# A change to a kernel

A Trainium2 kernel in Tile for eight cores. Each change is traced through the code before it is run; then its result is given, and at the end why.

## The inputs

From the reference program:

~~~python
kernel_name = 'mk_perceiver_d1_seqx_r2_a6c956'
~~~

The reference program's inputs, by name, type and shape, before any split over the cores:

~~~text
x: bfloat16 [8, 64, 512]
ctx_1024: bfloat16 [8, 1601, 512]
L0_xattn_Wq: bfloat16 [512, 512]
L0_xattn_bq: bfloat16 [512]
L0_xattn_Wk: bfloat16 [512, 512]
L0_xattn_bk: bfloat16 [512]
L0_xattn_Wv: bfloat16 [512, 512]
L0_xattn_bv: bfloat16 [512]
L0_xattn_ln_gamma: bfloat16 [512]
L0_xattn_ln_beta: bfloat16 [512]
L0_attn_q_weight: bfloat16 [512, 16, 32]
L0_attn_v_weight: bfloat16 [512, 16, 32]
L0_attn_out_w: bfloat16 [512, 512]
L0_attn_out_b: bfloat16 [512]
L0_ffn_w_q: bfloat16 [512, 512]
L0_ffn_w_k: bfloat16 [512, 512]
L0_ffn_w_gate: bfloat16 [512, 64]
L0_ffn_value_experts: bfloat16 [8, 8, 512, 64]
L0_ffn_output_experts: bfloat16 [8, 8, 64, 512]
~~~

## The kernel

This version passes the check below.

~~~python
import math
import concourse.bass as bass
from concourse import mybir
F = mybir.dt.float32
B = mybir.dt.bfloat16
R = mybir.dt.float32r
ALU = mybir.AluOpType
ACT = mybir.ActivationFunctionType
X = mybir.AxisListType.X
ALL = [list(range(8))]
EPS = 1e-5
def input_shard_spec():
    ax = ("core_a", "core_b", "hbm")
    return {
        "x": (ax, None, None),
        "ctx_1024": (ax, None, None),
        "L0_ffn_w_q": (None, ax),
        "L0_ffn_w_k": (None, ax),
        "L0_ffn_value_experts": (None, ax, None, None),
        "L0_ffn_output_experts": (None, ax, None, None),
    }
def kernel(tc, ins, outs):
    nc = tc.nc
    out = outs[0]
    v, s, g, te = nc.vector, nc.scalar, nc.gpsimd, nc.tensor
    with tc.sbuf_pool(name="sb", bufs=1) as sb, tc.psum_pool(name="ps", bufs=8) as pp:
        uid = [0]
        def T(shape, dt, name, tag=None):
            return sb.tile(shape, dt, name=name, tag=tag or name)
        def P(shape=None, dt=F):
            uid[0] += 1
            return pp.tile(shape or [128, 512], dt, name="ps%d" % uid[0], tag="ps")
        s.preload_act_table_set("natural_log_exp_and_others")
        ctx = ins["ctx_1024"][0]
        pieces = [1, 1, 3, 4, 3]
        ct = []
        ctt = []
        base = 0
        x_sb = T([64, 512], B, "x_sb")
        main = ctx[0:1536, :].rearrange("(p n) d -> p n d", n=12)
        for i, n in enumerate(pieces):
            if n == 1:
                c_ = T([128, 513], B, "ct%d" % i)
                v.memset(c_[:, 512:513], 1.0)
                ctt.append((c_[:, 0:512], main[:, base, :]))
                ct.append(c_[:])
            else:
                c_ = T([128, n, 513], B, "ct%d" % i)
                v.memset(c_[:, :, 512:513], 1.0)
                ctt.append((c_[:, :, 0:512], main[:, base : base + n, :]))
                ct += [c_[:, k, :] for k in range(n)]
            base += n
        ctail = T([65, 513], B, "ctail")
        v.memset(ctail[:, 512:513], 1.0)
        ct.append(ctail[:])
        wz = T([128, 512], B, "wz")
        v.memset(wz[:], 0.0)
        def load_ct(i):
            (s if i == 1 else nc.sync).dma_start(out=ctt[i][0], in_=ctt[i][1])
        def load_w(name, dst):
            nc.sync.dma_start(out=dst, in_=ins[name].rearrange("(n p) d -> p n d", p=128))
        def load_wT(name):
            w = T([128, 4, 512], B, name + "_T")
            nc.sync.dma_start_transpose(out=w[:], in_=ins[name][:])
            return w
        for i in range(5):
            load_ct(i)
        s.dma_start(out=x_sb[:], in_=ins["x"][0])
        s.dma_start(out=ctail[:, 0:512], in_=ctx[1536:1601, :])
        wv_t = load_wT("L0_xattn_Wv")
        wk_t = load_wT("L0_xattn_Wk")
        wq_t = load_wT("L0_xattn_Wq")
        bqk = T([4, 128], B, "bqk")
        s.dma_start(out=bqk[:], in_=ins["L0_xattn_bq"].rearrange("(c p) -> c p", p=128))
        def bload(name, n):
            t = T([n, 512], B, name)
            nc.sync.dma_start(out=t[:], in_=ins[name][:].partition_broadcast(n))
            return t
        bv_b = bload("L0_xattn_bv", 128)
        bk_b = bload("L0_xattn_bk", 128)
        ow_t = load_wT("L0_attn_out_w")
        gam = bload("L0_xattn_ln_gamma", 64)
        bet = bload("L0_xattn_ln_beta", 64)
        qw = T([128, 4, 512], B, "qw")
        nc.sync.dma_start(out=qw[:], in_=ins["L0_attn_q_weight"].rearrange("(n p) h d -> p n (h d)", p=128))
        vw = T([128, 4, 512], B, "vw")
        nc.sync.dma_start(out=vw[:], in_=ins["L0_attn_v_weight"].rearrange("(n p) h d -> p n (h d)", p=128))
        ob = bload("L0_attn_out_b", 64)
        wg_n = T([128, 4, 64], B, "wg_n")
        load_w("L0_ffn_w_gate", wg_n[:])
        fw = T([128, 4, 128], B, "fw")
        load_w("L0_ffn_w_q", fw[:, :, 0:64])
        load_w("L0_ffn_w_k", fw[:, :, 64:128])
        ve = T([128, 4, 8, 64], B, "ve")
        for c in range(4):
            nc.sync.dma_start(
                out=ve[:, c],
                in_=ins["L0_ffn_value_experts"].rearrange("e o (c p) k -> c p (e o) k", p=128)[c],
            )
        oe = T([128, 4, 512], B, "oe")
        nc.sync.dma_start(
            out=oe[:], in_=ins["L0_ffn_output_experts"].rearrange("(c e) o k d -> (e o k) c d", e=2)
        )
        idf = T([128, 128], F, "idf")
        g.memset(idf[:], 0.0)
        g.affine_select(out=idf[:], in_=idf[:], compare_op=ALU.not_equal, fill=1.0, base=0, pattern=[[-1, 128]], channel_multiplier=1)
        idb = T([128, 128], B, "idb")
        v.tensor_copy(idb[:], idf[:])
        idr = T([128, 128], R, "idr")
        g.tensor_copy(idr[:], idf[:])
        ones_b = T([128, 128], B, "ones_b")
        g.memset(ones_b[:], 1.0)
        tblf = T([64, 8], F, "tblf")
        g.iota(tblf[:], pattern=[[8, 8]], base=0, channel_multiplier=0, allow_small_or_imprecise_dtypes=True)
        hid = T([64, 1], F, "hid")
        pid = v.partition_id()
        v.tensor_copy(hid[:], tblf[:, bass.ds(pid, 1)])
        rowf = T([64, 8], F, "rowf")
        g.iota(rowf[:], pattern=[[-1, 8]], base=0, channel_multiplier=1, allow_small_or_imprecise_dtypes=True)
        selE = T([64, 8], B, "selE")
        v.tensor_scalar(selE[:], rowf[:], hid[:], None, op0=ALU.is_equal)
        selB = T([64, 8, 64], B, "selB")
        v.tensor_copy(selB[:], selE[:].unsqueeze(2).to_broadcast([64, 8, 64]))
        zt = T([128, 8, 16], F, "zt")
        g.memset(zt[:], 0.0)
        g.affine_select(out=zt[:], in_=zt[:], compare_op=ALU.not_equal, fill=1.0, base=0, pattern=[[-16, 8], [-1, 16]], channel_multiplier=1)
        zsel = T([128, 112], B, "zsel")
        g.memset(zsel[:], 0.0)
        v.tensor_reduce(zsel[:, 48:64], zt[:].rearrange("p r c -> p c r"), axis=X, op=ALU.max)
        pm = T([128, 16, 8], F, "pm")
        g.memset(pm[:], 0.0)
        g.affine_select(out=pm[:], in_=pm[:], compare_op=ALU.not_equal, fill=1.0, base=0, pattern=[[-8, 16], [-1, 8]], channel_multiplier=1)
        pmask = T([128, 8], F, "pmask")
        v.tensor_reduce(pmask[:], pm[:].rearrange("p r c -> p c r"), axis=X, op=ALU.max)
        v.tensor_scalar(pmask[:], pmask[:], -1.0, 30000.0, op0=ALU.add, op1=ALU.mult)
        cm = T([128, 64], F, "cm")
        g.memset(cm[:], 0.0)
        cmb = T([128, 64], B, "cmb")
        for u in range(2):
            g.affine_select(out=cm[64 * u : 64 * u + 64, :], in_=cm[64 * u : 64 * u + 64, :], compare_op=ALU.is_ge, fill=-1e30, base=0, pattern=[[-1, 64]], channel_multiplier=1)
        g.tensor_copy(cmb[:], cm[:])
        kvd = T([128, 4, 128], R, "kvd")
        bmask = T([128, 128], F, "bmask")
        g.memset(bmask[:], 0.0)
        for j in range(4):
            g.memset(bmask[32 * j : 32 * j + 32, 32 * j : 32 * j + 32], 1.0 / math.sqrt(32.0))
        mtd = T([128, 4, 128], R, "mtd")
        v.memset(mtd[:].bitcast(F), 0.0)
        q2x = T([128, 4, 4, 64], R, "q2x")
        v.memset(q2x[:].bitcast(F), 0.0)
        sqx = T([128, 4, 4, 64], R, "sqx")
        v.memset(sqx[:].bitcast(F), 0.0)
        bone = T([128, 4, 64], R, "bone")
        v.memset(bone[:].bitcast(F), 0.0)
        for j in range(4):
            g.memset(bone[32 * j : 32 * j + 32, j, :].bitcast(F), -0.5)
        onem = T([128, 128], R, "onem")
        g.memset(onem[:].bitcast(F), -1.0)
        cneg = T([128, 128], B, "cneg")
        g.memset(cneg[:], -1.0 / 512.0)
        atd = T([128, 4, 128], B, "atd")
        g.memset(atd[:], 0.0)
        epst = T([128, 1], F, "epst")
        v.memset(epst[:], EPS)
        def warm(p, trig, n):
            for _ in range(n):
                te.matmul(p, trig, wz[:], start=True, stop=True)
        aggr, first, rstd = [], [], []
        def ln_stats(src, nm, n=64):
            st = T([n, 6], F, nm + "_st")
            v.bn_stats(st[:], src)
            return ln_tail(st[:], nm, n)
        def ln_halves(src, nm, n=64):
            st = T([n, 2, 6], F, nm + "_st")
            for hf in range(2):
                v.bn_stats(st[:, hf, :], src[:, 256 * hf : 256 * hf + 256])
            return ln_tail(st[:].rearrange("p a b -> p (a b)"), nm, n)
        def ln_tail(st, nm, n):
            mv = T([n, 2], F, nm + "_mv")
            aggr.append(v.bn_aggr(mv[:], st))
            r2 = T([n, 1], F, nm + "_r2")
            first.append(s.activation(r2[:], mv[:, 1:2], ACT.Ln, bias=epst[:n, :]))
            rstd.append(s.activation(r2[:], r2[:], ACT.Exp, scale=-0.5))
            return mv, r2
        def transpose_rows(src, first, second, banks=None, heat=0):
            done = []
            for hf, use in ((0, first), (1, second)):
                p = banks[hf] if banks else P()
                if heat:
                    warm(p[:], wz[:, 0:128], heat)
                for c in range(2):
                    k = 128 * (2 * hf + c)
                    done.append(te.transpose(p[:, 64 * c : 64 * c + 64], src[:, k : k + 128], idf[:64, :64]))
                use(p[:, 0:128].rearrange("p (a b) -> p a b", a=2))
            return done
        def order(*ops):
            for a, b in zip(ops, ops[1:]):
                tc.add_manual_dep(
                    b.ins, a.ins.name, mybir.DependencyInfo(mybir.DependencyClass.NoSync, mybir.DependencyReason.DATA), reason="issue order"
                )
        def conv(nat, dst, engs):
            for c in range(4):
                engs[c](dst[:, c, :], nat[:, c, :])
        g0, g1, g2, g3 = P(), P(), P(), P()
        warm(g0[:], wz[:, 0:128], 4)
        def gram(i, b):
            C = ct[i]
            st, sp = i == 0, i == 12
            if b == 1:
                te.matmul(g1[:, 0:385], C[:, 128:256], C[:, 128:513], start=st, stop=sp)
            elif b == 0:
                te.matmul(g0[:], C[:, 0:128], C[:, 0:512], start=st, stop=sp)
                te.matmul(g1[:, 400:401], C[:, 0:128], C[:, 512:513], start=False, stop=sp, skip_group_check=True)
            elif b == 2:
                te.matmul(g2[:, 0:257], C[:, 256:384], C[:, 256:513], start=st, stop=sp)
            else:
                te.matmul(g3[:, 0:129], C[:, 384:512], C[:, 384:513], start=st, stop=sp)
        for i in range(9):
            for b in (1, 0, 2, 3):
                gram(i, b)
        for b in (0, 1, 2, 3):
            for i in range(9, 13):
                gram(i, b)
        wvT = T([128, 4, 512], R, "wvT")
        conv(wv_t, wvT, (v.tensor_copy, s.copy, g.tensor_copy, v.tensor_copy))
        wkT = T([128, 4, 512], R, "wkT")
        G = T([128, 4, 512], R, "G")
        sc = T([128, 4], F, "sc")
        def mirror(m):
            p = P([128, 4, 128])
            for k in range(m + 1, 4):
                te.matmul(p[:, k, :], G[:, m, 128 * k : 128 * k + 128], idr[:], start=True, stop=True)
            (v.tensor_copy if m == 1 else s.copy)(G[:, m + 1 : 4, 128 * m : 128 * m + 128], p[:, m + 1 : 4, :])
        v.tensor_copy(G[:, 0, :], g0[:])
        s.copy(G[:, 1, 128:512], g1[:, 0:384])
        v.tensor_copy(sc[:, 0:1], g1[:, 400:401])
        v.tensor_copy(sc[:, 1:2], g1[:, 384:385])
        v.tensor_copy(G[:, 2, 256:512], g2[:, 0:256])
        s.copy(G[:, 3, 384:512], g3[:, 0:128])
        v.tensor_copy(sc[:, 2:3], g2[:, 256:257])
        v.tensor_copy(sc[:, 3:4], g3[:, 128:129])
        mv0, r0 = ln_stats(x_sb[:], "ln0")
        xn = T([64, 512], F, "xn")
        v.tensor_scalar(xn[:], x_sb[:], mv0[:, 0:1], r0[:], op0=ALU.subtract, op1=ALU.mult)
        xh = T([64, 2, 512], R, "xh")
        g.tensor_copy(xh[:, 0, :], xn[:])
        g.tensor_tensor(xh[:, 1, :], xn[:], xh[:, 0, :].bitcast(F), op=ALU.subtract)
        xb = T([64, 512], F, "xb")
        g.tensor_tensor(xb[:], x_sb[:], bet[:], op=ALU.add)
        xnT = T([128, 4, 64], R, "xnT")
        bT = T([128, 4], F, "bT")
        conv(wk_t, wkT, (g.tensor_copy, g.tensor_copy, s.copy, v.tensor_copy))
        wqT = T([128, 4, 512], R, "wqT")
        T1 = T([128, 4, 512], R, "T1")
        pkv = None
        def t1_part(m):
            p = P()
            for k in range(4):
                te.matmul(p[:], G[:, k, 128 * m : 128 * m + 128], wvT[:, k, :], start=k == 0, stop=k == 3)
            if m:
                v.scalar_tensor_tensor(T1[:, m, :], bv_b[:], sc[:, m : m + 1], p[:], op0=ALU.mult, op1=ALU.add)
            else:
                for hf in range(2):
                    hs = slice(256 * hf, 256 * hf + 256)
                    v.scalar_tensor_tensor(T1[:, m, hs], bv_b[:, hs], sc[:, m : m + 1], p[:, hs], op0=ALU.mult, op1=ALU.add)
        def kv_part(m, c):
            cs = slice(128 * c, 128 * c + 128)
            te.matmul(
                pkv[c // 2][:, 128 * (c % 2) : 128 * (c % 2) + 128], wkT[:, m, cs], T1[:, m, cs], start=m == 3 and c % 2 == 0, stop=m == 0, skip_group_check=True
            )
        t1_part(3)
        mirror(2)
        t1_part(2)
        mirror(1)
        mirror(0)
        conv(wq_t, wqT, (g.tensor_copy, s.copy, g.tensor_copy, s.copy))
        pb = P([128, 4], B)
        te.transpose(pb[:], bqk[:], idb[:4, :4])
        v.tensor_copy(bT[:], pb[:])
        transpose_rows(xn, lambda p: v.tensor_copy(xnT[:, 0:2, :], p), lambda p: s.copy(xnT[:, 2:4, :], p))
        pkv = (P(), P())
        for c in range(4):
            kv_part(3, c)
        qT = T([128, 4, 64], R, "qT")
        pqw = P([64, 512])
        for c in range(4):
            te.matmul(pqw[:], xnT[:, c, :], wqT[:, c, :], start=c == 0, stop=c == 3)
        qf = T([64, 512], F, "qf")
        s.copy(qf[:], pqw[:])
        t1_part(1)
        for c in range(4):
            kv_part(2, c)
        bkr = T([128, 512], R, "bkr")
        g.tensor_copy(bkr[:], bk_b[:])
        u = T([128, 512], R, "u", "ct4")
        uf = u[:].bitcast(F)
        v.tensor_scalar(uf, wv_t[:, 0, :], sc[:, 0:1], None, op0=ALU.mult)
        for k in range(1, 4):
            v.scalar_tensor_tensor(uf, wv_t[:, k, :], sc[:, k : k + 1], uf, op0=ALU.mult, op1=ALU.add)
        v.scalar_tensor_tensor(u[:], bv_b[:], 1601.0 / 128.0, uf, op0=ALU.mult, op1=ALU.add)
        pq = P([128, 4, 64])
        for o in range(4):
            te.transpose(pq[:, o, :], qf[:, 128 * o : 128 * o + 128], idf[:64, :64])
        v.tensor_tensor(qT[:], pq[:], bT[:, 0:4].unsqueeze(2).to_broadcast([128, 4, 64]), op=ALU.add)
        t1_part(0)
        for c in range(4):
            cs = slice(128 * c, 128 * c + 128)
            te.matmul(pkv[c // 2][:, 128 * (c % 2) : 128 * (c % 2) + 128], bkr[:, cs], u[:, cs], start=False, stop=False, skip_group_check=True)
        for c in range(4):
            kv_part(1, c)
        for c in range(4):
            kv_part(0, c)
        isq = 1.0 / math.sqrt(32.0)
        for hf in range(2):
            hs = slice(2 * hf, 2 * hf + 2)
            v.tensor_tensor(
                kvd[:, hs, :], pkv[hf][:, 0:256].rearrange("p (a b) -> p a b", a=2), bmask[:].unsqueeze(1).to_broadcast([128, 2, 128]), op=ALU.mult
            )
        r = P([64, 512])
        for k in range(2):
            te.matmul(r[:], idr[0:64, 0:64], xh[:, k, :], start=k == 0, stop=False, skip_group_check=True)
        for c in range(4):
            te.matmul(r[:, 128 * c : 128 * c + 128], qT[:, c, :], kvd[:, c, :], start=False, stop=True, skip_group_check=True)
        mv1, r1 = ln_halves(r, "ln1")
        rg = T([64, 512], F, "rg")
        v.scalar_tensor_tensor(rg[:], r[:], mv1[:, 0:1], gam[:], op0=ALU.subtract, op1=ALU.mult)
        x1 = T([64, 512], F, "x1")
        v.scalar_tensor_tensor(x1[:], rg[:], r1[:], xb[:], op0=ALU.mult, op1=ALU.add)
        qwr = T([128, 4, 512], R, "qwr")
        pcm = P()
        for k in range(4):
            te.matmul(pcm[:], cneg[:], qw[:, k, :], start=k == 0, stop=k == 3)
        cms = T([128, 512], F, "cms")
        order(rstd[-1], s.copy(cms[:], pcm[:]))
        for k in range(4):
            (v if k % 2 else g).tensor_tensor(qwr[:, k, :], qw[:, k, :], cms[:], op=ALU.add)
        owT = T([128, 4, 512], R, "owT")
        for c in range(3):
            (s.copy if c % 2 else g.tensor_copy)(owT[:, c, :], ow_t[:, c, :])
        last_weight = g.tensor_copy(owT[:, 3, :], ow_t[:, 3, :])
        tc.hold_ready_signals(ALL, last_weight.ins)
        pm_ = P([128, 4, 128])
        for c in range(4):
            cs = slice(128 * c, 128 * c + 128)
            for m in range(4):
                te.matmul(pm_[:, c, :], vw[:, m, cs], qw[:, m, cs], start=m == 0, stop=m == 3)
        for j in range(4):
            js = slice(32 * j, 32 * j + 32)
            order(rstd[-1], s.mul(mtd[js, :, js], pm_[js, :, js], isq))
        W2 = T([128, 4, 512], R, "W2")
        w2p = [P() for c in range(4)]
        def w2m(c):
            return te.matmul(w2p[c][:], mtd[:, c, :], owT[:, c, :], start=True, stop=True)
        w2o = [w2m(0), w2m(1)]
        def exchange(dst, src, sems_inc=16, **pat):
            with tc.collective(replica_groups=ALL, shared_outs=[dst], sems=1) as cc:
                (recv,) = cc.sems
                cc.remote_dma_broadcast_einops(dst, src, remote_sem=recv, **pat)
                cc.wait_inc(recv, sems_inc, acquire=[dst])
        x1t = T([64, 512], F, "x1t")
        exchange(x1t[:], x1[:], rearrange="R (S p) f -> S (R p) f", sizes={"p": 8})
        ptr = (P(), P())
        po = []
        _, r2 = ln_stats(x1t[:], "ln2")
        xn1T = T([128, 4, 64], R, "xn1T")
        ev = []
        w2o += transpose_rows(x1t, lambda p: ev.append(s.copy(xn1T[:, 0:2, :], p)), lambda p: ev.append(s.copy(xn1T[:, 2:4, :], p)), ptr)
        w2o += [w2m(2), w2m(3)]
        order(*w2o)
        w2c = [(v.tensor_copy if c == 2 else s.copy)(W2[:, c, :], w2p[c][:]) for c in range(4)]
        qn = T([64, 512], F, "qn")
        for hf in range(2):
            hs = slice(256 * hf, 256 * hf + 256)
            pqn = P([64, 256])
            for c in range(4):
                te.matmul(pqn[:], xn1T[:, c, :], qwr[:, c, hs], start=c == 0, stop=c == 3)
            if hf:
                order(w2c[0], ev[0], ev[1], first[-1], rstd[-1], w2c[1], s.mul(qn[:, hs], pqn[:], r2[:]), w2c[3])
            else:
                order(aggr[-1], w2c[2], v.tensor_scalar(qn[:, hs], pqn[:], r2[:], None, op0=ALU.mult))
        qs = T([128, 4, 64], R, "qs")
        sq = T([128, 4, 64], R, "sq")
        qsf = qs[:].bitcast(F)
        sqa = []
        for hg in range(2):
            hc = slice(2 * hg, 2 * hg + 2)
            pqt = P([128, 2, 64])
            for o in range(2):
                k = 128 * (2 * hg + o)
                te.transpose(pqt[:, o, :], qn[:, k : k + 128], idf[:64, :64])
            if hg:
                sqa.insert(1, s.copy(qs[:, hc, :], pqt[:]))
            else:
                v.tensor_copy(qs[:, hc, :], pqt[:])
            for j in range(4):
                js = slice(32 * j, 32 * j + 32)
                v.tensor_copy(q2x[js, hc, j, :], qsf[js, hc, :])
            po.append(g.tensor_tensor(sq[:, hc, :], qsf[:, hc, :], qsf[:, hc, :], op=ALU.mult))
            for j in range(4):
                js = slice(32 * j, 32 * j + 32)
                if hg and j > 1:
                    v.scalar_tensor_tensor(sqx[js, hc, j, :], qsf[js, hc, :], 0.5, qsf[js, hc, :], op0=ALU.mult, op1=ALU.mult)
                else:
                    sqa.append(s.activation(sqx[js, hc, j, :], qsf[js, hc, :], ACT.Square, scale=math.sqrt(0.5)))
        qhi = T([64, 512], B, "qhi")
        po.append(g.tensor_copy(qhi[:], qn[:]))
        qlo = T([64, 512], B, "qlo")
        po.append(g.tensor_tensor(qlo[:], qn[:], qhi[:], op=ALU.subtract))
        pcf = P()
        for k in range(4):
            te.matmul(pcf[:, 0:64], cneg[:], wg_n[:, k, :], start=k == 0, stop=k == 3)
        for k in range(4):
            te.matmul(pcf[:, 64:192], cneg[:], fw[:, k, :], start=k == 0, stop=k == 3)
        cmf = T([128, 192], F, "cmf", "ct2")
        sqa.append(s.copy(cmf[:], pcf[:, 0:192]))
        order(*sqa)
        wgr = T([128, 4, 64], R, "wgr")
        po.append(g.tensor_tensor(wgr[:], wg_n[:], cmf[:, 0:64].unsqueeze(1).to_broadcast([128, 4, 64]), op=ALU.add))
        x1b = T([64, 512], F, "x1b")
        po.append(g.tensor_tensor(x1b[:], x1t[:], ob[:], op=ALU.add))
        po.append(g.tensor_tensor(fw[:], fw[:], cmf[:, 64:192].unsqueeze(1).to_broadcast([128, 4, 128]), op=ALU.add))
        order(*po)
        Sm = T([64, 4, 32, 8], F, "Sm")
        E = T([64, 4, 4, 64], B, "E")
        pSs = []
        sm_mm = [[], []]
        for c in range(4):
            pS = P([64, 256])
            pSs.append(pS)
            for n, (l, rr) in enumerate(((qs[:, c, :], q2x[:, c]), (sq[:, c, :], bone[:]), (onem[:, 0:64], sqx[:, c]))):
                sm_mm[c // 2].append(te.matmul(pS[:], l, rr.rearrange("p a b -> p (a b)"), start=n == 0, stop=n == 2))
        pe = [sm_mm[k][n] for k in range(2) for n in (0, 1, 3, 4, 2, 5)]
        for c in range(4):
            pS = pSs[c]
            smi = v.scalar_tensor_tensor(
                Sm[:, c],
                pS[:].rearrange("p (a b) -> p a b", b=8),
                0.0,
                pmask[0:64].unsqueeze(1).to_broadcast([64, 32, 8]),
                op0=ALU.min,
                op1=ALU.add,
            )
            Ei = s.activation(E[:, c].rearrange("p j s -> p (j s)"), Sm[:, c].rearrange("p a b -> p (a b)"), ACT.Exp, scale=2.0 * isq)
        pqT = T([128, 4, 64], R, "pqT")
        pcv = P()
        def fill(k):
            return te.matmul(pcv[:], cneg[:], ve[:, k].rearrange("p e k -> p (e k)"), start=k == 0, stop=k == 3)
        for hg in range(2):
            pb_ = P()
            if hg == 0:
                pe.append(te.matmul(pb_[:], wz[:, 0:128], wz[:], start=True, stop=True))
                order(*pe)
            psu = pb_[:, 0:128].rearrange("p (a b) -> p a b", a=2)
            pv = P([128, 2, 64])
            for cc_ in range(2):
                c = 2 * hg + cc_
                for j in range(4):
                    psi = te.matmul(psu[32 * j : 32 * j + 32, cc_, :], ones_b[0:64, 0:32], E[:, c, j, :], start=True, stop=True, tile_position=(0, 32 * j))
            for cc_ in range(2):
                c = 2 * hg + cc_
                for j in range(4):
                    js = slice(32 * j, 32 * j + 32)
                    hs = slice(128 * c + 32 * j, 128 * c + 32 * j + 32)
                    e = E[:, c, j, :]
                    te.matmul(pv[js, cc_, :], qhi[:, hs], e, start=True, stop=False, tile_position=(0, 32 * j))
                    pvi = te.matmul(pv[js, cc_, :], qlo[:, hs], e, start=False, stop=True, tile_position=(0, 32 * j))
            if hg:
                order(*pe[-1:], fill(0))
                order(psi, fill(1))
                order(pvi, fill(2), fill(3))
            rc = T([128, 2, 64], F, "rc%d" % hg)
            i = s.activation(rc[:], psu, ACT.Ln)
            order(Ei, i)
            Ei = s.activation(rc[:], rc[:], ACT.Exp, scale=-1.0)
            order(i, Ei)
            pqi = v.tensor_tensor(pqT[:, 2 * hg : 2 * hg + 2, :], pv[:], rc[:], op=ALU.mult)
        cmv = T([128, 512], F, "cmv", "wvT")
        s.copy(cmv[:], pcv[:])
        vei = po[-1]
        for k in range(4):
            i = g.tensor_tensor(ve[:, k].rearrange("p e k -> p (e k)"), ve[:, k].rearrange("p e k -> p (e k)"), cmv[:], op=ALU.add)
            order(vei, i)
            vei = i
        x2 = T([64, 512], F, "x2")
        for hf in range(2):
            hs = slice(256 * hf, 256 * hf + 256)
            pb_ = P()
            pa2 = pb_[0:64, 0:256]
            for c in range(4):
                te.matmul(pa2, pqT[:, c, :], W2[:, c, hs], start=c == 0, stop=c == 3)
            v.tensor_tensor(x2[:, hs], pa2, x1b[:, hs], op=ALU.add)
        x2s = T([16, 4, 512], F, "x2s", "wqT")
        for a in range(4):
            nc.sync.dma_start(out=x2s[:, a, :], in_=x2[16 * a : 16 * a + 16, :])
        x2T = T([128, 256], B, "x2T")
        x2R = T([128, 4, 64], R, "x2R")
        x2p = []
        ev = []
        def cast(hf):
            def use(p):
                ev.append(s.copy(x2T[:, 128 * hf : 128 * hf + 128].rearrange("p (a b) -> p a b", a=2), p))
                x2p.append(p)
            return use
        transpose_rows(x2, cast(0), cast(1), heat=1)
        for hf in range(2):
            ev.append(s.copy(x2R[:, 2 * hf : 2 * hf + 2, :], x2p[hf]))
        _, r3 = ln_halves(x2, "ln3")
        order(*ev, first[-1])
        nr = T([64, 1], F, "nr")
        v.tensor_scalar(nr[:], r3[:], -1.0, None, op0=ALU.mult)
        dr = T([64, 64], R, "dr")
        v.tensor_scalar(dr[:], idf[0:64, 0:64], nr[:], None, op0=ALU.mult)
        pg = P()
        warm(pg[:], wz[:, 0:128], 2)
        for c in range(4):
            te.matmul(pg[0:64, 0:64], x2R[:, c, :], wgr[:, c, :], start=c == 0, stop=c == 3)
        pg3 = pg[0:64, 0:64].rearrange("p (a b) -> p a b", a=8)
        prb = P()
        warm(prb[:], wz[:, 0:128], 3)
        te.matmul(prb[:, 0:64], onem[0:64, :], dr[:], start=True, stop=True)
        rb = T([128, 64], F, "rb")
        s.copy(rb[:], prb[:, 0:64])
        pqk = P()
        warm(pqk[:], x2T[:, 0:128], 2)
        gx = T([64, 8], F, "gx")
        v.tensor_reduce(gx[:], pg3, axis=X, op=ALU.max)
        gs_ = T([64, 2, 8], F, "gs_")
        s.activation(gs_[:, 0, :], gx[:], ACT.Exp, scale=nr[:])
        oh = T([64, 8, 8], F, "oh")
        v.tensor_tensor(oh[:], pg3, gx[:].unsqueeze(2).to_broadcast([64, 8, 8]), op=ALU.is_equal)
        v.tensor_scalar(gs_[:, 0, :], gs_[:, 0, :], 1.0, None, op0=ALU.add)
        v.reciprocal(gs_[:, 0, :], gs_[:, 0, :])
        v.tensor_scalar(gs_[:, 1, :], gs_[:, 0, :], r3[:], None, op0=ALU.mult)
        gm = T([64, 2, 8, 8], F, "gm")
        pgt = P([64, 2, 64])
        for k in range(2):
            v.tensor_tensor(gm[:, k], oh[:], gs_[:, k, :].unsqueeze(2).to_broadcast([64, 8, 8]), op=ALU.mult)
            te.transpose(pgt[:, k, :], gm[:, k].rearrange("p a b -> p (a b)"), idf[:64, :64])
        gmT = T([64, 2, 64], B, "gmT")
        v.tensor_copy(gmT[:], pgt[:])
        xa = T([128, 8, 256], B, "xa")
        ra = T([128, 8, 64], F, "ra", "ct3")
        ga = T([64, 8, 128], B, "ga")
        with tc.collective(replica_groups=ALL, shared_outs=[xa[:], ra[:], ga[:]], sems=3) as cc:
            for k, (d, m) in enumerate(((xa, x2T[:]), (ra, rb[:]), (ga, gmT[:].rearrange("p a b -> p (a b)")))):
                cc.remote_dma_broadcast_einops(d[:], m, remote_sem=cc.sems[k], repeat="R p f -> S p R f")
                cc.wait_inc(cc.sems[k], 16, acquire=[d[:]])
        xv = xa[:].rearrange("q r (c t p) -> q c t r p", c=4, t=8)
        xp = T([128, 4, 8, 8, 8], B, "xp", "L0_xattn_Wq_T")
        for c in range(4):
            xpi = (v.tensor_copy, v.tensor_copy, s.copy, s.copy)[c](xp[:, c], xv[:, c])
        qT3 = T([64, 8, 64], B, "qT3")
        kT3 = T([64, 8, 64], B, "kT3")
        mm = []
        vo = []
        for c in range(4):
            mm.append(te.matmul(pqk[:], fw[:, c, :], xv[:, c], start=c == 0, stop=c == 3))
        rv = ra[:].rearrange("q r (t p) -> q t r p", t=8)
        for d, rows in ((qT3, slice(0, 64)), (kT3, slice(64, 128))):
            vo.append(
                v.tensor_tensor(
                    d[:].rearrange("q t (r p) -> q t r p", r=8), pqk[rows].rearrange("q (t r p) -> q t r p", t=8, r=8), rv[rows], op=ALU.mult
                )
            )
        vg = T([128, 4, 8, 64], B, "vg", "L0_xattn_Wv_T")
        vs = T([128, 4, 2, 64], B, "vs")
        gp = T([64, 8, 8, 8], B, "gp")
        gmv = T([128, 4, 8], F, "gmv")
        def values(a, mid=None):
            p = P([128, 8, 64])
            for c in range(4):
                mm.append(
                    te.matmul(
                        p[:].rearrange("q e k -> q (e k)"), xp[:, c, 2 * a : 2 * a + 2].rearrange("q t r p -> q (t r p)"), ve[:, c].rearrange("q e k -> q (e k)"), start=c == 0, stop=c == 3
                    )
                )
                if mid is not None and c == 2:
                    attend(mid)
            return p
        def choose(a, p):
            vo.append(v.tensor_tensor(vg[:, a], p[:], gmv[:, a, :].unsqueeze(2).to_broadcast([128, 8, 64]), op=ALU.mult))
            for n, (o, x, y) in enumerate((
                (vg[:, a, 0:4], vg[:, a, 0:4], vg[:, a, 4:8]),
                (vg[:, a, 0:2], vg[:, a, 0:2], vg[:, a, 2:4]),
                (vs[:, a], vg[:, a, 0:1].to_broadcast([128, 2, 64]), vg[:, a, 1:2].to_broadcast([128, 2, 64])),
            )):
                e = v if a == 3 or n == 0 else g
                i = e.tensor_tensor(o, x, y, op=ALU.add)
                if e is v:
                    vo.append(i)
        avT = T([128, 512], B, "avT")
        og = T([128, 4, 512], B, "og", "L0_xattn_Wk_T")
        def attend(a):
            pav = P([128, 128])
            mm.append(te.matmul(pav[:], vs[:, a].rearrange("q e k -> q (e k)"), aT[:, a, :], start=True, stop=True))
            s.copy(avT[:, 128 * a : 128 * a + 128], pav[:])
        def gate(a):
            ns = slice(128 * a, 128 * a + 128)
            vo.append(v.tensor_tensor(og[:, :, ns], gmB[:, :, ns], avT[:, ns].unsqueeze(1).to_broadcast([128, 4, 128]), op=ALU.mult))
        pv0 = values(0)
        gq = T([64, 8, 8, 8], B, "gq")
        s.copy(gq[:], ga[:, :, 64:128].rearrange("q r (t p) -> q t r p", t=8))
        gpi = g.tensor_copy(gp[:], ga[:, :, 0:64].rearrange("q r (t p) -> q t r p", t=8))
        x2r = T([16, 2, 512], R, "x2r")
        order(gpi, g.tensor_copy(x2r[:, 1, :], x2s[:, 3, :]), g.tensor_copy(x2r[:, 0, :], x2s[:, 1, :]))
        pgv = P([128, 4, 8])
        for a in range(4):
            mm.append(te.matmul(pgv[:, a, :], gq[:, 2 * a : 2 * a + 2].rearrange("q t r p -> q (t r p)"), selE[:], start=True, stop=True))
        vo.append(v.tensor_copy(gmv[:], pgv[:]))
        choose(0, pv0)
        ao = []
        gmB = T([128, 4, 512], B, "gmB", "G")
        def gates(c):
            p = P()
            mm.append(te.matmul(p[:], selB[:, 2 * c : 2 * c + 2, :].rearrange("q a b -> q (a b)"), gp[:].rearrange("q t r p -> q (t r p)"), start=True, stop=True))
            ao.append(s.copy(gmB[:, c, :], p[:]))
        gates(0)
        gates(1)
        psim = P([128, 4, 64])
        mm.append(te.matmul(psim[:], idb[:], cmb[:].unsqueeze(1).to_broadcast([128, 4, 64]), start=True, stop=False, skip_group_check=True))
        for t in range(8):
            a, u = t // 2, t % 2
            mm.append(te.matmul(psim[64 * u : 64 * u + 64, a, :], qT3[:, t, :], kT3[:, t, :], start=False, stop=True, tile_position=(0, 64 * u), skip_group_check=True))
        mx = T([128, 4], F, "mx")
        vo.append(v.tensor_reduce(mx[:], psim[:], axis=X, op=ALU.max))
        sm = T([128, 4, 64], F, "sm")
        vo.append(v.tensor_tensor(sm[:], psim[:], mx[:].unsqueeze(2).to_broadcast([128, 4, 64]), op=ALU.subtract))
        gates(2)
        gates(3)
        pv1 = values(1)
        for u in range(2):
            rows = slice(64 * u, 64 * u + 64)
            ao.append(s.activation(atd[rows, :, rows], sm[rows], ACT.Exp, scale=0.125))
        choose(1, pv1)
        pv2 = values(2)
        pat = P([128, 4, 128], B)
        for a in range(4):
            mm.append(te.transpose(pat[:, a, :], atd[:, a, :], idb[:]))
        aT = T([128, 4, 128], B, "aT")
        ao.append(s.copy(aT[:], pat[:]))
        order(*ao)
        rs = T([128, 4], F, "rs")
        choose(2, pv2)
        pv3 = values(3, 0)
        gate(0)
        prs = P([128, 4])
        for a in range(4):
            mm.append(te.matmul(prs[:, a : a + 1], aT[:, a, :], ones_b[:, 0:1], start=True, stop=True))
        vo.append(v.reciprocal(rs[:], prs[:]))
        attend(1)
        choose(3, pv3)
        k = len(vo)
        gate(1)
        vo.insert(k - 3, vo.pop())
        ys = T([128, 4, 512], B, "ys", "wkT")
        yr = T([128, 4, 512], B, "yr", "T1")
        za = T([128, 4, 512], B, "za", "wvT")
        z = T([16, 4, 512], B, "z", "L0_attn_out_w_T")
        with tc.collective(replica_groups=ALL, shared_outs=[yr[:], za[:]], sems=8) as cc:
            def scaled(on_v, o, i, a):
                if on_v:
                    vo.append(v.tensor_scalar(o, i, rs[:, a : a + 1], None, op0=ALU.mult))
                else:
                    s.mul(o, i, rs[:, a : a + 1])
            def send_y(a, mid=None):
                ns = slice(128 * a, 128 * a + 128)
                if a < 3:
                    p = P()
                    for c in range(4):
                        mm.append(te.matmul(p[:], og[:, c, ns], oe[:, c, :], start=c == 0, stop=c == 3))
                        if c == 1 and mid is not None:
                            attend(mid)
                            gate(mid)
                    scaled(a == 1, ys[:, a, :], p[:], a)
                else:
                    for hf in range(2):
                        hs = slice(256 * hf, 256 * hf + 256)
                        p = P([128, 256])
                        for c in range(4):
                            mm.append(te.matmul(p[:], og[:, c, ns], oe[:, c, hs], start=c == 0, stop=c == 3))
                        scaled(hf == 0, ys[:, a, hs], p[:], a)
                cc.remote_dma_broadcast_einops(
                    yr[:, a, :], ys[:, a, :], remote_sem=cc.sems[a], rearrange="R (u S p) f -> S (R u p) f", sizes={"u": 2, "p": 8}
                )
            def send_z(a):
                cc.wait_inc(cc.sems[a], 16, acquire=[yr[:, a, :]])
                for hf in range(2):
                    hs = slice(256 * hf, 256 * hf + 256)
                    pz = pre[a][hf] if a % 2 else P([16, 256])
                    mm.append(te.matmul(pz[:], zsel[:, 48:64], yr[:, a, hs], start=a % 2 == 0, stop=True, skip_group_check=True))
                    if a % 2 == 0:
                        v.tensor_tensor(z[:, a, hs], pz[:], x2s[:, a, hs], op=ALU.add)
                    else:
                        (s.copy if hf or a == 1 else v.tensor_copy)(z[:, a, hs], pz[:])
                cc.remote_dma_broadcast_einops(
                    za[:, a, :], z[:, a, :], remote_sem=cc.sems[4 + a], repeat="R (u p) f -> S (u R p) f", sizes={"p": 8}
                )
            send_y(0, 2)
            send_y(1, 3)
            send_y(2)
            send_y(3)
            pre = {}
            for a in (1, 3):
                pre[a] = (P([16, 256]), P([16, 256]))
                for hf in range(2):
                    mm.append(
                        te.matmul(pre[a][hf][:], idr[0:16, 0:16], x2r[:, a // 2, 256 * hf : 256 * hf + 256], start=True, stop=False, skip_group_check=True)
                    )
            for a in range(4):
                send_z(a)
            for a in range(4):
                cc.wait_inc(cc.sems[4 + a], 16, acquire=[za[:, a, :]])
        order(*mm)
        order(*vo)
        for a in range(4):
            (s, nc.sync, s, nc.sync)[a].dma_start(out=out[2 * a : 2 * a + 2].rearrange("t n f -> (t n) f"), in_=za[:, a, :])
~~~

## The check

Each version is built for the chip and then run in the instruction-level simulator with its race detector on. The run must end, and the outputs must be finite and agree with the reference within bounds. A version can fail by a data race, a semaphore race, a deadlock, NaN or inf, wrong values, a read of memory that it has not written, or a refusal by the build. The simulator fills memory that was never written with NaN and refuses most reads of bytes that still belong to an earlier tile. Tile gives a tile its slot at its first write; tiles of one tag take their slots in the order in which the code first writes them, while other ready work may be reordered; a deadlock over slots is found when the kernel is built. The race detector takes semaphore waits and drains, with what follows from them, as order. Queue order serves between TensorE's matmuls and transposes, except in the row-tile case below; on another engine it does not order a compute instruction's write after an earlier compute instruction's read, whatever the distance. It also counts as data races, when nothing orders them, two engines on one PSUM bank and 32-partition quadrant, reads included; two matmuls from different row tiles of one tiling mode into one bank and quadrant; and two Pool instructions in which different Q7 cores both read or both write the same 16 partitions, the cores being counted from each operand's start partition. A wait on an engine's compute instruction covers its earlier compute instructions. Most reads of SBUF or PSUM bytes last written under another tensor's name are refused, padding included.

## Change 1, to the kernel above

~~~diff
--- before.py
+++ after.py
@@ -163,8 +163,7 @@
         epst = T([128, 1], F, "epst")
         v.memset(epst[:], EPS)
         def warm(p, trig, n):
-            for _ in range(n):
-                te.matmul(p, trig, wz[:], start=True, stop=True)
+            return [te.matmul(p, trig, wz[:], start=True, stop=True) for _ in range(n)]
         aggr, first, rstd = [], [], []
         def ln_stats(src, nm, n=64):
             st = T([n, 6], F, nm + "_st")
@@ -186,8 +185,8 @@
             done = []
             for hf, use in ((0, first), (1, second)):
                 p = banks[hf] if banks else P()
-                if heat:
-                    warm(p[:], wz[:, 0:128], heat)
+                if heat and hf == 0:
+                    done += warm(p[:], wz[:, 0:128], heat)
                 for c in range(2):
                     k = 128 * (2 * hf + c)
                     done.append(te.transpose(p[:, 64 * c : 64 * c + 64], src[:, k : k + 128], idf[:64, :64]))
@@ -427,9 +426,9 @@
         for c in range(4):
             pS = P([64, 256])
             pSs.append(pS)
-            for n, (l, rr) in enumerate(((qs[:, c, :], q2x[:, c]), (sq[:, c, :], bone[:]), (onem[:, 0:64], sqx[:, c]))):
+            for n, (l, rr) in enumerate(((sq[:, c, :], bone[:]), (qs[:, c, :], q2x[:, c]), (onem[:, 0:64], sqx[:, c]))):
                 sm_mm[c // 2].append(te.matmul(pS[:], l, rr.rearrange("p a b -> p (a b)"), start=n == 0, stop=n == 2))
-        pe = [sm_mm[k][n] for k in range(2) for n in (0, 1, 3, 4, 2, 5)]
+        pe = [sm_mm[k][n] for k in range(2) for n in (0, 3, 1, 4, 2, 5)]
         for c in range(4):
             pS = pSs[c]
             smi = v.scalar_tensor_tensor(
@@ -444,30 +443,24 @@
         pqT = T([128, 4, 64], R, "pqT")
         pcv = P()
         def fill(k):
-            return te.matmul(pcv[:], cneg[:], ve[:, k].rearrange("p e k -> p (e k)"), start=k == 0, stop=k == 3)
+            return te.matmul(pcv[:], cneg[:], ve[:, k].rearrange("p e k -> p (e k)"), start=k == 0, stop=k == 3, skip_group_check=True)
         for hg in range(2):
-            pb_ = P()
-            if hg == 0:
-                pe.append(te.matmul(pb_[:], wz[:, 0:128], wz[:], start=True, stop=True))
-                order(*pe)
-            psu = pb_[:, 0:128].rearrange("p (a b) -> p a b", a=2)
+            psb = P()
+            pe.append(fill(hg))
+            psu = psb[:, 0:128].rearrange("p (a b) -> p a b", a=2)
             pv = P([128, 2, 64])
             for cc_ in range(2):
                 c = 2 * hg + cc_
                 for j in range(4):
-                    psi = te.matmul(psu[32 * j : 32 * j + 32, cc_, :], ones_b[0:64, 0:32], E[:, c, j, :], start=True, stop=True, tile_position=(0, 32 * j))
-            for cc_ in range(2):
-                c = 2 * hg + cc_
+                    pe.append(te.matmul(psu[32 * j : 32 * j + 32, cc_, :], ones_b[0:64, 0:32], E[:, c, j, :], start=True, stop=True, tile_position=(0, 32 * j)))
                 for j in range(4):
                     js = slice(32 * j, 32 * j + 32)
                     hs = slice(128 * c + 32 * j, 128 * c + 32 * j + 32)
                     e = E[:, c, j, :]
-                    te.matmul(pv[js, cc_, :], qhi[:, hs], e, start=True, stop=False, tile_position=(0, 32 * j))
-                    pvi = te.matmul(pv[js, cc_, :], qlo[:, hs], e, start=False, stop=True, tile_position=(0, 32 * j))
+                    pe.append(te.matmul(pv[js, cc_, :], qhi[:, hs], e, start=True, stop=False, tile_position=(0, 32 * j)))
+                    pe.append(te.matmul(pv[js, cc_, :], qlo[:, hs], e, start=False, stop=True, tile_position=(0, 32 * j)))
             if hg:
-                order(*pe[-1:], fill(0))
-                order(psi, fill(1))
-                order(pvi, fill(2), fill(3))
+                pe += [fill(2), fill(3)]
             rc = T([128, 2, 64], F, "rc%d" % hg)
             i = s.activation(rc[:], psu, ACT.Ln)
             order(Ei, i)
@@ -482,13 +475,15 @@
             order(vei, i)
             vei = i
         x2 = T([64, 512], F, "x2")
+        pa2 = (P([64, 256]), P([64, 256]))
+        for hg in range(2):
+            for hf in range(2):
+                hs = slice(256 * hf, 256 * hf + 256)
+                for c in (2 * hg, 2 * hg + 1):
+                    pe.append(te.matmul(pa2[hf][:], pqT[:, c, :], W2[:, c, hs], start=c == 0, stop=c == 3, skip_group_check=True))
         for hf in range(2):
             hs = slice(256 * hf, 256 * hf + 256)
-            pb_ = P()
-            pa2 = pb_[0:64, 0:256]
-            for c in range(4):
-                te.matmul(pa2, pqT[:, c, :], W2[:, c, hs], start=c == 0, stop=c == 3)
-            v.tensor_tensor(x2[:, hs], pa2, x1b[:, hs], op=ALU.add)
+            v.tensor_tensor(x2[:, hs], pa2[hf][:], x1b[:, hs], op=ALU.add)
         x2s = T([16, 4, 512], F, "x2s", "wqT")
         for a in range(4):
             nc.sync.dma_start(out=x2s[:, a, :], in_=x2[16 * a : 16 * a + 16, :])
@@ -501,7 +496,7 @@
                 ev.append(s.copy(x2T[:, 128 * hf : 128 * hf + 128].rearrange("p (a b) -> p a b", a=2), p))
                 x2p.append(p)
             return use
-        transpose_rows(x2, cast(0), cast(1), heat=1)
+        pe += transpose_rows(x2, cast(0), cast(1), heat=1)
         for hf in range(2):
             ev.append(s.copy(x2R[:, 2 * hf : 2 * hf + 2, :], x2p[hf]))
         _, r3 = ln_halves(x2, "ln3")
@@ -511,17 +506,17 @@
         dr = T([64, 64], R, "dr")
         v.tensor_scalar(dr[:], idf[0:64, 0:64], nr[:], None, op0=ALU.mult)
         pg = P()
-        warm(pg[:], wz[:, 0:128], 2)
-        for c in range(4):
-            te.matmul(pg[0:64, 0:64], x2R[:, c, :], wgr[:, c, :], start=c == 0, stop=c == 3)
+        pe += warm(pg[:], wz[:, 0:128], 2)
+        for c in range(4):
+            pe.append(te.matmul(pg[0:64, 0:64], x2R[:, c, :], wgr[:, c, :], start=c == 0, stop=c == 3))
         pg3 = pg[0:64, 0:64].rearrange("p (a b) -> p a b", a=8)
         prb = P()
-        warm(prb[:], wz[:, 0:128], 3)
-        te.matmul(prb[:, 0:64], onem[0:64, :], dr[:], start=True, stop=True)
+        pe += warm(prb[:], wz[:, 0:128], 3)
+        pe.append(te.matmul(prb[:, 0:64], onem[0:64, :], dr[:], start=True, stop=True))
         rb = T([128, 64], F, "rb")
         s.copy(rb[:], prb[:, 0:64])
         pqk = P()
-        warm(pqk[:], x2T[:, 0:128], 2)
+        pe += warm(pqk[:], x2T[:, 0:128], 2)
         gx = T([64, 8], F, "gx")
         v.tensor_reduce(gx[:], pg3, axis=X, op=ALU.max)
         gs_ = T([64, 2, 8], F, "gs_")
@@ -533,11 +528,12 @@
         v.tensor_scalar(gs_[:, 1, :], gs_[:, 0, :], r3[:], None, op0=ALU.mult)
         gm = T([64, 2, 8, 8], F, "gm")
         pgt = P([64, 2, 64])
+        gi, gt = [], []
         for k in range(2):
-            v.tensor_tensor(gm[:, k], oh[:], gs_[:, k, :].unsqueeze(2).to_broadcast([64, 8, 8]), op=ALU.mult)
-            te.transpose(pgt[:, k, :], gm[:, k].rearrange("p a b -> p (a b)"), idf[:64, :64])
+            gi.append(v.tensor_tensor(gm[:, k], oh[:], gs_[:, k, :].unsqueeze(2).to_broadcast([64, 8, 8]), op=ALU.mult))
+            gt.append(te.transpose(pgt[:, k, :], gm[:, k].rearrange("p a b -> p (a b)"), idf[:64, :64]))
         gmT = T([64, 2, 64], B, "gmT")
-        v.tensor_copy(gmT[:], pgt[:])
+        gmi = v.tensor_copy(gmT[:], pgt[:])
         xa = T([128, 8, 256], B, "xa")
         ra = T([128, 8, 64], F, "ra", "ct3")
         ga = T([64, 8, 128], B, "ga")
@@ -547,14 +543,15 @@
                 cc.wait_inc(cc.sems[k], 16, acquire=[d[:]])
         xv = xa[:].rearrange("q r (c t p) -> q c t r p", c=4, t=8)
         xp = T([128, 4, 8, 8, 8], B, "xp", "L0_xattn_Wq_T")
-        for c in range(4):
-            xpi = (v.tensor_copy, v.tensor_copy, s.copy, s.copy)[c](xp[:, c], xv[:, c])
+        xpi = [(v.tensor_copy, v.tensor_copy, s.copy, s.copy)[c](xp[:, c], xv[:, c]) for c in range(4)]
+        order(gi[1], xpi[0], xpi[1], gmi)
         qT3 = T([64, 8, 64], B, "qT3")
         kT3 = T([64, 8, 64], B, "kT3")
         mm = []
         vo = []
         for c in range(4):
             mm.append(te.matmul(pqk[:], fw[:, c, :], xv[:, c], start=c == 0, stop=c == 3))
+        mm = pe + mm[:1] + gt + mm[1:]
         rv = ra[:].rearrange("q r (t p) -> q t r p", t=8)
         for d, rows in ((qT3, slice(0, 64)), (kT3, slice(64, 128))):
             vo.append(
@@ -564,7 +561,7 @@
             )
         vg = T([128, 4, 8, 64], B, "vg", "L0_xattn_Wv_T")
         vs = T([128, 4, 2, 64], B, "vs")
-        gp = T([64, 8, 8, 8], B, "gp")
+        gp = ga[:, :, 0:64].rearrange("q r (t p) -> q t r p", t=8)
         gmv = T([128, 4, 8], F, "gmv")
         def values(a, mid=None):
             p = P([128, 8, 64])
@@ -574,8 +571,8 @@
                         p[:].rearrange("q e k -> q (e k)"), xp[:, c, 2 * a : 2 * a + 2].rearrange("q t r p -> q (t r p)"), ve[:, c].rearrange("q e k -> q (e k)"), start=c == 0, stop=c == 3
                     )
                 )
-                if mid is not None and c == 2:
-                    attend(mid)
+                if mid is not None and c == mid[0]:
+                    mid[1]()
             return p
         def choose(a, p):
             vo.append(v.tensor_tensor(vg[:, a], p[:], gmv[:, a, :].unsqueeze(2).to_broadcast([128, 8, 64]), op=ALU.mult))
@@ -598,11 +595,16 @@
             ns = slice(128 * a, 128 * a + 128)
             vo.append(v.tensor_tensor(og[:, :, ns], gmB[:, :, ns], avT[:, ns].unsqueeze(1).to_broadcast([128, 4, 128]), op=ALU.mult))
         pv0 = values(0)
+        x2r = T([16, 5, 256], R, "x2r")
+        rsplit = [(3, 0), (3, 1), (1, 0), (1, 1), (2, 1)]
+        gqv = ga[:, :, 64:128].rearrange("q r (t p) -> q t r p", t=8)
         gq = T([64, 8, 8, 8], B, "gq")
-        s.copy(gq[:], ga[:, :, 64:128].rearrange("q r (t p) -> q t r p", t=8))
-        gpi = g.tensor_copy(gp[:], ga[:, :, 0:64].rearrange("q r (t p) -> q t r p", t=8))
-        x2r = T([16, 2, 512], R, "x2r")
-        order(gpi, g.tensor_copy(x2r[:, 1, :], x2s[:, 3, :]), g.tensor_copy(x2r[:, 0, :], x2s[:, 1, :]))
+        s.copy(gq[:, 0:4], gqv[:, 0:4])
+        gqi = g.tensor_copy(gq[:, 4:8], gqv[:, 4:8])
+        pool = [vei, gqi]
+        for k, (a, h) in enumerate(rsplit):
+            pool.append(g.tensor_copy(x2r[:, k, :], x2s[:, a, 256 * h : 256 * h + 256]))
+        order(*pool)
         pgv = P([128, 4, 8])
         for a in range(4):
             mm.append(te.matmul(pgv[:, a, :], gq[:, 2 * a : 2 * a + 2].rearrange("q t r p -> q (t r p)"), selE[:], start=True, stop=True))
@@ -612,7 +614,7 @@
         gmB = T([128, 4, 512], B, "gmB", "G")
         def gates(c):
             p = P()
-            mm.append(te.matmul(p[:], selB[:, 2 * c : 2 * c + 2, :].rearrange("q a b -> q (a b)"), gp[:].rearrange("q t r p -> q (t r p)"), start=True, stop=True))
+            mm.append(te.matmul(p[:], selB[:, 2 * c : 2 * c + 2, :].rearrange("q a b -> q (a b)"), gp, start=True, stop=True))
             ao.append(s.copy(gmB[:, c, :], p[:]))
         gates(0)
         gates(1)
@@ -632,16 +634,17 @@
             rows = slice(64 * u, 64 * u + 64)
             ao.append(s.activation(atd[rows, :, rows], sm[rows], ACT.Exp, scale=0.125))
         choose(1, pv1)
-        pv2 = values(2)
         pat = P([128, 4, 128], B)
-        for a in range(4):
-            mm.append(te.transpose(pat[:, a, :], atd[:, a, :], idb[:]))
         aT = T([128, 4, 128], B, "aT")
-        ao.append(s.copy(aT[:], pat[:]))
+        def turn():
+            for a in range(4):
+                mm.append(te.transpose(pat[:, a, :], atd[:, a, :], idb[:]))
+            ao.append(s.copy(aT[:], pat[:]))
+        pv2 = values(2, (1, turn))
         order(*ao)
         rs = T([128, 4], F, "rs")
         choose(2, pv2)
-        pv3 = values(3, 0)
+        pv3 = values(3, (1, lambda: attend(0)))
         gate(0)
         prs = P([128, 4])
         for a in range(4):
@@ -686,12 +689,13 @@
                 cc.wait_inc(cc.sems[a], 16, acquire=[yr[:, a, :]])
                 for hf in range(2):
                     hs = slice(256 * hf, 256 * hf + 256)
-                    pz = pre[a][hf] if a % 2 else P([16, 256])
-                    mm.append(te.matmul(pz[:], zsel[:, 48:64], yr[:, a, hs], start=a % 2 == 0, stop=True, skip_group_check=True))
-                    if a % 2 == 0:
+                    on_pe = (a, hf) in pre
+                    pz = pre[a, hf] if on_pe else P([16, 256])
+                    mm.append(te.matmul(pz[:], zsel[:, 48:64], yr[:, a, hs], start=not on_pe, stop=True, skip_group_check=True))
+                    if on_pe:
+                        (v.tensor_copy if (a, hf) == (3, 0) else s.copy)(z[:, a, hs], pz[:])
+                    else:
                         v.tensor_tensor(z[:, a, hs], pz[:], x2s[:, a, hs], op=ALU.add)
-                    else:
-                        (s.copy if hf or a == 1 else v.tensor_copy)(z[:, a, hs], pz[:])
                 cc.remote_dma_broadcast_einops(
                     za[:, a, :], z[:, a, :], remote_sem=cc.sems[4 + a], repeat="R (u p) f -> S (u R p) f", sizes={"p": 8}
                 )
@@ -700,12 +704,10 @@
             send_y(2)
             send_y(3)
             pre = {}
-            for a in (1, 3):
-                pre[a] = (P([16, 256]), P([16, 256]))
-                for hf in range(2):
-                    mm.append(
-                        te.matmul(pre[a][hf][:], idr[0:16, 0:16], x2r[:, a // 2, 256 * hf : 256 * hf + 256], start=True, stop=False, skip_group_check=True)
-                    )
+            for k in (2, 3, 4, 0, 1):
+                p = P([16, 256])
+                pre[rsplit[k]] = p
+                mm.append(te.matmul(p[:], idr[0:16, 0:16], x2r[:, k, :], start=True, stop=False, skip_group_check=True))
             for a in range(4):
                 send_z(a)
             for a in range(4):
~~~

### Trace

1. Hunks in order.
 - `warm` returns its matmuls. `transpose_rows` heats only `hf == 0` and adds the warms to `done`.
 - Similarity loop: the `sq`/`bone` product comes first, with pe index order (0,3,1,4,2,5).
 - `fill` gains `skip_group_check`. The dummy `wz` matmul and the three `order` lines go. `fill` and all the psu/pv matmuls enter `pe`, and psu/pv interleave per c.
 - `pa2` becomes two PSUM tiles, walked by head group.
 - The x2 transposes and the pg, prb and pqk warms and matmuls enter `pe`.
 - `gi`, `gt`, `gmi` and `xpi` are kept, with `order(gi[1], xpi[0], xpi[1], gmi)`. `mm = pe + mm[:1] + gt + mm[1:]`.
 - `gp` becomes a view of `ga`. `values` takes a `(c, function)` pair.
 - `x2r` is [16,5,256] with `rsplit`. `gq` is split between ScalarE and Pool. There is a new `pool` chain.
 - `turn` moves the `pat` transposes into `values(2)`, and `attend(0)` moves to c=1.
 - `pre` holds five banks keyed (a,hf).

2. Heat. For hf=1 the bank now receives only two transposes, at columns 0:64 and 64:128. Is anything past 128 read? `use(p[:, 0:128]...)` and the later `x2R` copies through `x2p` read 0:128 only, and each fp32 transpose fills 128 partitions by 64 columns. Every byte read is written.

3. Similarity sums. For c=0 the first matmul is `sq`×`bone` with start, then `qs`, then `onem` with stop, so the sum of three terms is the same. `sm_mm[0]` holds c0 at 0,1,2 and c1 at 3,4,5. The chain is c0n0, c1n0, c0n1, c1n1, c0n2, c1n2, so each start precedes its followers and each bank opens in code order. `sq` comes from the head of Pool's `po` chain and needs only `qs`. Correct.

4. Does removing the full-bank `wz` write leave psu partly unwritten? For hg=0, cc_=0..1 and j=0..3 write rows 32j..32j+31, columns 64cc_..64cc_+63, which is all 128×128 that `psu` reads. Each psu group is a single matmul, so cc_=1's start clears only bits of a finished group. In `pv`, the `qhi` start and `qlo` stop are adjacent in the chain for each j, so no start falls between them in that quadrant. PSUM rule 2 of the Trainium skill's PSUM page is kept. All tile positions are (0,32j), one row tile.

5. `fill`: trip hg=0 does fill(0), start, and hg=1 does fill(1). Afterwards fill(2) and fill(3), stop, follow. Only `pcv` is its bank, so the interleaved starts elsewhere leave its bits alone. `ve` is rewritten only by Pool adds that read `cmv`, copied from the finished `pcv`. Correct.

6. Slots here: pS0..pS3, pcv, psb0, pv0 and psb1 make eight. pv1 needs pS0 back, and its reader `smi` for c=0 needs only pS0. The two pa2 tiles need two more. pS1 and pS2 are freed by `smi` ops that ask nothing of later TensorE work. No cycle.

7. pa2 chain: hg=0 gives hf0 c0,c1 then hf1 c0,c1, and hg=1 gives c2,c3 of both. The starts sit at c=0 in two different banks, and the first writes run hf0 then hf1 as in the code. The add reads one PSUM input and one SBUF input. Legal.

8. Suspicion: `mm[:1] + gt` puts the first `pqk` matmul, which reads `xa`, ahead of the gate transposes that feed `gmT` and thus the third broadcast. Does that wait on itself? The matmul waits on `cc.wait_inc(cc.sems[0], 16, acquire=[xa])`. That broadcast sends `x2T`, which needs neither gt nor `gmT`. Then gt[0], gt[1], `gmi`, and the ga send follow. Semaphores 0, 1 and 2 are separate, 16 each. Across cores every xa send precedes every ga dependence, so no ring forms.

9. The same question on VectorE: `order(gi[1], xpi[0], xpi[1], gmi)`. xpi[0] and xpi[1] need `xa`, and gmi then needs pgt. Nothing in `xa`'s send needs gmi. The edge from `xpi[1]` to `gmi` points against the code order, and so does the existing `vo.insert(k - 3, vo.pop())`, which puts a later gate before earlier adds; such edges do no harm as long as they close no cycle together with the dependencies, the slot order and the other chains. `pgt` opens after pqk's warm and before pv0 in both code and chain, so slot order agrees.

10. `gp` view: [64, t, r, p] with steps 8, 128, 1, a partition plus three free dims, the form `xv[:, c]` already has as a moving operand. The bytes come from the `ga` broadcast, acquired under `ga`'s name, and `ga` has its own tag, so nothing overwrites them. K=64 matches `selB`. Closed.

11. `gq`: ScalarE writes t 0..3 and Pool t 4..7, and `pgv` for a=0..3 reads t 2a, 2a+1, so all eight are written. Pool operands are bf16 SBUF from partition 0. The x2r copies also start at partition 0 in `x2s` and `x2r`, so core numbering is the same for neighbours. The chain vei, gqi, five copies waits on `ga`, whose send needs none of them.

12. `x2r` content: k=0..4 hold (3,0),(3,1),(1,0),(1,1),(2,1), each 256 wide. `pre[rsplit[k]]` uses the same k, so (2,1) gets `x2s[:, 2, 256:512]`. send_z: a=0 adds on VectorE for both halves; a=1 copies; a=2 adds half 0 and copies half 1; a=3 copies both. Every residual is counted once. Five pre banks, two for a=0 and one for (2,0) total eight at most, and the earlier ones free in turn. The send_y banks ahead of them are freed by `scaled`, which reads only those matmuls' results and `rs`; its VectorE calls also follow the earlier gates in `vo`.

13. `turn`: at c=1 of `values(2)` pv2 is already opened, then `pat` opens. The transposes need `atd`, from the Exp of `sm`, itself from psim, which sits ahead in `mm`. In `vo`, `sm` precedes choose(1). In `ao`, the gmB copies precede the Exps, and the aT copy ends the list before `order(*ao)`. pv2's open accumulation is in another bank. The transposes lead to no later TensorE work. `attend(0)` at c=1 of values(3) reads `vs[:,0]` from choose(0) and `aT`; both come earlier.

14. `mm` is rebound in the kernel's scope before the closures append, so they append to the new list, and `order(*mm)` covers `pe`. pe's own order follows data: pa2, x2 transposes, pg, prb (needs `dr` from r3), pqk warm (needs `x2T`). None of these feeds backwards.

15. Weighing: no access lacks a writer, no bank that the change touches is shared by two open groups, and no chain closes on itself. The riskiest place is the first pqk matmul and xpi copies set before the ga send. It closes because `wait_inc(cc.sems[k], 16, acquire=[d[:]])` is per destination and the xa send reads `x2T` and needs neither `gt` nor `gmi`. The remaining doubt is how the builder treats these against-code edges around the collective. A pass is forecast.

Verdict before the run: it passes the check (chance of passing: 82 in 100).

### Result

The version passed the check.

## Why change 1 passed

A near version deadlocked:

~~~text
concourse.bass_interp.DeadlockException: Deadlock detected!
Core 0, ins I-601, InstMatmult from kernel.py::430 deadlocked waiting for instruction I-606, InstMatmult from kernel.py::430 to start in instruction I-601
Core 0, ins I-602, InstMatmult from kernel.py::430 deadlocked waiting for instruction I-601, InstMatmult from kernel.py::430 to start in instruction I-602
Core 0, ins I-607, InstMatmult from kernel.py::430 deadlocked waiting for instruction I-601, InstMatmult from kernels/tile_own_5
~~~

From that version to this one (the hunks that bear on the fault; 8 others are left out):

~~~diff
--- before.py
+++ after.py
@@ -427,7 +427,7 @@
             pS = P([64, 256])
             pSs.append(pS)
-            for n, (l, rr) in enumerate(((qs[:, c, :], q2x[:, c]), (sq[:, c, :], bone[:]), (onem[:, 0:64], sqx[:, c]))):
+            for n, (l, rr) in enumerate(((sq[:, c, :], bone[:]), (qs[:, c, :], q2x[:, c]), (onem[:, 0:64], sqx[:, c]))):
                 sm_mm[c // 2].append(te.matmul(pS[:], l, rr.rearrange("p a b -> p (a b)"), start=n == 0, stop=n == 2))
-        pe = [sm_mm[k][n] for k in range(2) for n in (1, 4, 0, 3, 2, 5)]
+        pe = [sm_mm[k][n] for k in range(2) for n in (0, 3, 1, 4, 2, 5)]
         for c in range(4):
             pS = pSs[c]
~~~

The easiest place to break was the similarity chain. Three matmuls for each `c` write one bank `pS`, the first with `start=n == 0`. Tile tracks the write-after-write order of those products, so `pe` must list a bank's products in the order the code issues them.

The passing version loops `sq`/`bone`, then `qs`/`q2x`, then `onem`/`sqx`. It chains `for n in (0, 3, 1, 4, 2, 5)`: products 0 and 3 open their banks, 1 and 4 follow, 2 and 5 close. `sq` now runs first because the loop was reordered too.

The near version kept `qs` first in the loop but chained `(1, 4, 0, 3, 2, 5)`. Product 1, without start, had to precede 4, and 4 precede 0, the start matmul, while product 1 writes the same bytes after 0. That closes 0 → 1 → 4 → 0. The message fits: I-601 waits for I-606 and I-602 for I-601, all matmuls from one code line. Likely I-601 is product 0, I-602 product 1 and I-606 product 4; the line for I-607 is cut and not needed. By the diff's header, line 430 is the `sm_mm` matmul. The message shows two edges of the loop, 4 → 0 and 0 → 1; the third, 1 → 4, is in the near version's printed chain. The ordering rule comes from Tile's dependency tracking and the code.

The last edge of `order(gi[1], xpi[0], xpi[1], gmi)` and the one from `mm[:1]` to `gt` run against code order but reverse no data dependency.

On a chip. No chip run of this version is shown, and a pass in the simulator leaves that open.

The trace in hindsight. The forecast was right. Step 3 decided it: it listed c0n0, c1n0, c0n1, c1n1, c0n2, c1n2 and noted that each start precedes its followers, which is the exact property the near version lost. Step 15 ranked another place as riskiest, the first `pqk` matmul and the `xpi` copies ahead of the `ga` send; the pass settles its open doubt about edges against code order around the collective. Step 1 is false in "the three `order` lines go": four are removed, `order(*pe)` among them. It also puts the `pqk` matmuls into `pe`, where only that bank's warms go; the others stay in `mm`. Step 13 is false in "The transposes lead to no later TensorE work": `aT` feeds `attend` and the `prs` matmuls; what holds is that the transposes wait for no later TensorE work. The slot counts of steps 6 and 12, eight each, and the five residual pieces of step 12 recount correctly.

To carry over. When a hand-written issue chain reorders matmuls that accumulate in one PSUM bank, check that the chain lists each bank's products in the order the code issues them, start matmul first. To issue a later product first, the loop that gives it its start flag must be reordered as well.
